# A change to a kernel

A Trainium2 kernel in Tile for eight cores. Each change is traced through the code before it is run; then its result is given, and at the end why.

## The inputs

From the reference program:

~~~python
kernel_name = 'mk_seq_postln_d1_jaxref_r8_f10af3'
~~~

The reference program's inputs, by name, type and shape, before any split over the cores:

~~~text
L0_attn_x: bfloat16 [4, 512, 128]
L0_attn_W_qkv: bfloat16 [384, 128]
L0_attn_W_out: bfloat16 [128, 128]
L0_ffn_gate_w: bfloat16 [64, 128]
L0_ffn_gate_bias: bfloat16 [64]
L0_ffn_Wg: bfloat16 [64, 88, 128]
L0_ffn_Wu: bfloat16 [64, 88, 128]
L0_ffn_Wd: bfloat16 [64, 128, 88]
L0_ffn_Sg: bfloat16 [176, 128]
L0_ffn_Su: bfloat16 [176, 128]
L0_ffn_Sd: bfloat16 [128, 176]
~~~

## The kernel

This version passes the check below.

~~~python
import numpy as np
import ml_dtypes
import concourse.bass as bass
from concourse import mybir
F32 = mybir.dt.float32
BF = mybir.dt.bfloat16
F16 = mybir.dt.float16
ACT = mybir.ActivationFunctionType
ALU = mybir.AluOpType
CORES = ("core_a", "core_b", "hbm")
SC = 0.0625
DEN_MIN = 1e-6 * (8.0 ** 0.5) * SC
def input_shard_spec():
    return {
        "L0_attn_x": (("core_a", "core_b"), None, None),
        "L0_ffn_Wg": (CORES, None, None),
        "L0_ffn_Wu": (CORES, None, None),
        "L0_ffn_Wd": (CORES, None, None),
        "L0_ffn_Sg": (CORES, None),
        "L0_ffn_Su": (CORES, None),
        "L0_ffn_Sd": (None, CORES),
    }
def _tables():
    p = np.arange(128)
    causal = (p[:, None] <= p[None, :]) * SC
    head = (p[:, None] // 8 == np.arange(16)[None, :]) * SC
    blk = np.repeat(head[:, :, None], 9, axis=2).reshape(128, 144)
    jm = (p[:, None] // 8 % 4 == np.arange(4)[None, :]).astype(np.float32)
    fl = np.tile(np.array([[0.0, 1.0]], np.float32), (128, 1))
    c32 = np.concatenate([jm, fl], axis=1).astype(np.float32)
    tab = np.concatenate([causal.astype(np.float16), blk.astype(np.float16),
                          np.ascontiguousarray(c32).view(np.float16)], axis=1)
    e2 = np.zeros((65, 8, 128))
    for c in range(8):
        for r in range(120):
            e2[8 * c + r % 8, c, r] = 1.0
        e2[64, c, 120:] = 1.0
    return np.ascontiguousarray(tab), e2.reshape(65, 1024).astype(ml_dtypes.bfloat16)
def kernel(tc, ins, outs):
    nc = tc.nc
    PE, DVE, ACTE, POOL, SP = nc.tensor, nc.vector, nc.scalar, nc.gpsimd, nc.sync
    ins = {k: v[tuple(slice(None) for _ in v.shape)] for k, v in ins.items()}
    out = outs[0][:, :, :]
    tab_np, e2_np = _tables()
    tab_d = nc.inline_tensor(tab_np, "ctab")
    e2_d = nc.inline_tensor(e2_np, "e2tab")
    x_d = ins["L0_attn_x"]
    from contextlib import ExitStack
    with ExitStack() as es:
        cst = es.enter_context(tc.sbuf_pool(name="cst", bufs=1))
        wk = es.enter_context(tc.sbuf_pool(name="wk", bufs=1))
        rot = es.enter_context(tc.sbuf_pool(name="rot", bufs=6))
        ps = es.enter_context(tc.psum_pool(name="ps", bufs=7))
        pacc = es.enter_context(tc.psum_pool(name="pacc", bufs=1))
        def bank(dt=F32):
            return ps.tile([128, 512 if dt == F32 else 1024], dt, name="bank", tag="bank")
        wA = wk.tile([128, 8, 1152], BF, name="wA")
        wB = wk.tile([128, 8, 1152], BF, name="wB")
        every = wk.tile([128, 8, 256], BF, name="every")
        cc = es.enter_context(tc.collective(replica_groups=[list(range(8))],
                                            shared_outs=[wA[:], wB[:], every[:]], sems=3))
        es.enter_context(tc.manual_schedule())
        def send(k, dst, src):
            n = cc.remote_dma_broadcast_einops(dst[:], src, remote_sem=cc.sems[k], repeat="R p f -> S p R f")
            cc.wait_inc(cc.sems[k], n, acquire=[dst[:]])
        xs = wk.tile([128, 4, 128], BF, name="xs")
        wq = wk.tile([128, 3, 128], BF, name="wq")
        natG = wk.tile([128, 768], BF, name="natG")
        natU = wk.tile([128, 768], BF, name="natU")
        natD = wk.tile([128, 768], BF, name="natD")
        tab = cst.tile([128, 284], F16, name="tab")
        wo = wk.tile([128, 128], BF, name="wo")
        gw = wk.tile([64, 128], BF, name="gw")
        gbias = cst.tile([128, 64], BF, name="gbias")
        e2 = cst.tile([65, 8, 128], BF, name="e2")
        SP.dma_start(out=xs[:], in_=x_d[0].rearrange("(c p) e -> p c e", p=128))
        ACTE.dma_start(out=wq[:], in_=ins["L0_attn_W_qkv"].rearrange("(s o) e -> o s e", o=128))
        DVE.memset(natG[96:128, :], 0.0)
        DVE.memset(natU[96:128, :], 0.0)
        DVE.memset(natD[:], 0.0)
        gu = []
        for nat, w, s in ((natG, "L0_ffn_Wg", "L0_ffn_Sg"), (natU, "L0_ffn_Wu", "L0_ffn_Su")):
            W = ins[w].rearrange("e i h -> e (i h)")
            S = ins[s].rearrange("i h -> (i h)")
            gu.append([(nat[0:112, :], W[:, 0:14 * 768].rearrange("e (i f) -> i e f", i=14)),
                       (nat[112:120, 0:512], W[:, 14 * 768:88 * 128]),
                       (nat[120:123, :], S[0:3 * 768].rearrange("(r f) -> r f", r=3)),
                       (nat[123:124, 0:512], S[3 * 768:22 * 128].rearrange("(r f) -> r f", r=1))])
        for k in range(4):
            SP.dma_start(out=gu[0][k][0], in_=gu[0][k][1])
            ACTE.dma_start(out=gu[1][k][0], in_=gu[1][k][1])
            if k == 0:
                SP.dma_start(out=tab[:], in_=tab_d[:, :])
        SP.dma_start(out=wo[:], in_=ins["L0_attn_W_out"])
        SP.dma_start(out=gw[:], in_=ins["L0_ffn_gate_w"])
        SP.dma_start(out=gbias[:], in_=ins["L0_ffn_gate_bias"].partition_broadcast(128))
        SP.dma_start(out=e2[:], in_=e2_d[:, :].rearrange("k (c r) -> k c r", c=8))
        ACTE.preload_act_table(ACT.Exp)
        idb = cst.tile([128, 128], BF, name="idb")
        idh = cst.tile([128, 128], F16, name="idh")
        idf = cst.tile([128, 128], F32, name="idf")
        neg = cst.tile([128, 128], BF, name="neg")
        def ident(t):
            POOL.memset(t[:], 0.0)
            POOL.affine_select(out=t[:], in_=t[:], compare_op=ALU.not_equal, fill=1.0,
                               base=0, pattern=[[-1, 128]], channel_multiplier=1)
        ident(idb)
        nD = natD[:].rearrange("h (e i) -> h e i", e=8)
        POOL.dma_start(out=nD[:, :, 0:88], in_=ins["L0_ffn_Wd"].rearrange("e h i -> h e i"))
        POOL.dma_start(out=nD[:, 0:3, 90:96], in_=ins["L0_ffn_Sd"][:, 0:18].rearrange("h (r t) -> h r t", t=6))
        POOL.dma_start(out=nD[:, 3, 90:94], in_=ins["L0_ffn_Sd"][:, 18:22])
        POOL.memset(neg[:], 0.0)
        POOL.affine_select(out=neg[:], in_=neg[:], compare_op=ALU.is_ge, fill=-1.0e30,
                           base=0, pattern=[[1, 128]], channel_multiplier=-1)
        POOL.tensor_copy(idh[:], idb[:])
        ident(idf)
        ones = cst.tile([1, 128], BF, name="ones")
        mone = cst.tile([128, 1], F32, name="mone")
        V = wk.tile([128, 4, 16, 9], F16, name="V")
        DVE.memset(ones[:], 1.0)
        DVE.memset(mone[:], -1.0)
        DVE.memset(V[:, :, :, 8:9], 1.0)
        one512 = ones[:].unsqueeze(1).to_broadcast([1, 4, 128])
        one256 = ones[:].unsqueeze(1).to_broadcast([1, 2, 128])
        half_pe = PE.partition_id() % 2
        half_dv = DVE.partition_id() % 2
        xT = wk.tile([128, 512], BF, name="xT")
        wqT = wk.tile([128, 384], BF, name="wqT")
        pb = bank(BF)
        for c in range(4):
            PE.transpose(pb[:, c * 128:(c + 1) * 128], xs[:, c, :], idb[:])
        DVE.tensor_copy(xT[:], pb[:, 0:512])
        pb = bank(BF)
        for c in range(3):
            PE.transpose(pb[:, c * 128:(c + 1) * 128], wq[:, c, :], idb[:])
        ACTE.copy(wqT[:], pb[:, 0:384])
        own = xT[:, bass.ds(half_pe * 256, 256)]
        pqk = bank()
        PE.matmul(pqk[:].rearrange("p (a b) -> p a b", b=128), lhsT=ones[:], rhs=one512, start=True, stop=False,
                  skip_group_check=True)
        PE.matmul(pqk[:, 0:256], lhsT=wqT[:, 0:128], rhs=own, start=False, stop=False, skip_group_check=True)
        PE.matmul(pqk[:, 256:512], lhsT=wqT[:, 128:256], rhs=own, start=False, stop=True, skip_group_check=True)
        qkT = wk.tile([128, 512], F16, name="qkT")
        eqk = wk.tile([128, 512], F32, name="eqk")
        ACTE.activation(eqk[:], pqk[:], ACT.Exp, bias=mone[:])
        DVE.scalar_tensor_tensor(qkT[:], eqk[:], 1.0, pqk[:], op0=ALU.min, op1=ALU.max)
        jm = tab[:, 272:280].bitcast(F32)
        fl = tab[:, 280:284].bitcast(F32)
        qx = wk.tile([128, 4, 256], F16, name="qx")
        for j in range(4):
            eng = DVE if j < 2 else POOL
            eng.tensor_scalar(qx[:, j, :], qkT[:, 0:256], jm[:, j:j + 1], None, op0=ALU.mult)
        K = wk.tile([128, 4, 128], F16, name="K")
        for g in (1, 0):
            pkv = bank()
            for c in range(2):
                if g == 0:
                    lt = xT[:, c * 128:(c + 1) * 128]
                else:
                    lt = xT[:, bass.ds(half_pe * 256 + c * 128, 128)]
                PE.matmul(pkv[:, c * 256:(c + 1) * 256], lhsT=lt, rhs=wqT[:, 128:384], start=(c == 0), stop=False,
                          skip_group_check=True)
                PE.matmul(pkv[:, c * 256:c * 256 + 128], lhsT=ones[:], rhs=ones[:],
                          start=False, stop=(c == 1), skip_group_check=True)
            pv = pkv[:].rearrange("p (c s d) -> p c s d", c=2, s=2)
            ek = rot.tile([128, 2, 128], F32, name="ek")
            ACTE.activation(ek[:], pv[:, :, 0, :], ACT.Exp, bias=mone[:])
            DVE.scalar_tensor_tensor(K[:, 2 * g:2 * g + 2, :], ek[:], 1.0, pv[:, :, 0, :], op0=ALU.min, op1=ALU.max)
            ACTE.copy(V[:, 2 * g:2 * g + 2, :, 0:8], pv[:, :, 1, :].rearrange("p c (h d) -> p c h d", h=16))
        ACTE.preload_act_table(ACT.Silu)
        mineA = wk.tile([128, 3, 384], BF, name="mineA")
        mineB = wk.tile([128, 3, 384], BF, name="mineB")
        def wtrans(w, nat):
            pb = bank(BF)
            for t in range(6):
                if w < 2:
                    src = nat[:, t * 128:(t + 1) * 128]
                else:
                    src = natP[:, t, :]
                PE.transpose(pb[:, t * 128:(t + 1) * 128], src, idb[:])
            return pb
        att = [wk.tile([128, 4, 4, 128], F16, name=f"att{c}") for c in range(2)]
        causal4 = tab[:, 0:128].unsqueeze(1).to_broadcast([128, 4, 128])
        neg4 = neg[:].unsqueeze(1).to_broadcast([128, 4, 128])
        def scores(c, r):
            on_act = r % 2 == 1
            pa = bank()
            pa3 = pa[:].rearrange("p (j l) -> p j l", j=4)
            if on_act:
                PE.matmul(pa3, lhsT=idb[:], rhs=neg4, start=True, stop=False)
            PE.matmul(pa3, lhsT=qkT[32 * r:32 * r + 32, 256 + c * 128:256 + (c + 1) * 128],
                      rhs=qx[32 * r:32 * r + 32, :, c * 128:(c + 1) * 128], start=not on_act, stop=True)
            if on_act:
                ACTE.activation(att[c][:, r], pa3, ACT.Relu, scale=SC)
            else:
                DVE.tensor_tensor(att[c][:, r], pa3, causal4, op=ALU.mult)
        natP = wk.tile([128, 6, 128], BF, name="natP")
        for a in (0, 3):
            POOL.tensor_copy(natP[:, a:a + 3, :].rearrange("h t (i e) -> h t i e", e=8),
                             natD[:].rearrange("h (e i t) -> h t i e", e=8, t=6)[:, a:a + 3])
        pG = wtrans(0, natG)
        ACTE.copy(mineA[:, 0], pG[:, 0:384])
        pU = wtrans(1, natU)
        ACTE.copy(mineA[:, 1], pU[:, 0:384])
        pD = wtrans(2, natD)
        ACTE.copy(mineA[:, 2], pD[:, 0:384])
        send(0, wA, mineA[:].rearrange("p w f -> p (w f)"))
        for r in range(4):
            scores(0, r)
        DVE.tensor_copy(mineB[:, 0], pG[:, 384:768])
        DVE.tensor_copy(mineB[:, 1], pU[:, 384:768])
        DVE.tensor_copy(mineB[:, 2], pD[:, 384:768])
        send(1, wB, mineB[:].rearrange("p w f -> p (w f)"))
        flag = cst.tile([128, 1], F32, name="flag")
        DVE.tensor_copy(flag[:], fl[:, bass.ds(half_dv, 1)])
        smask = cst.tile([128, 288], F16, name="smask")
        DVE.tensor_scalar(smask[:, 0:144], tab[:, 128:272], flag[:], None, op0=ALU.mult)
        DVE.tensor_copy(smask[:, 144:288], tab[:, 128:272])
        pS = bank()
        Vf = V[:].rearrange("p c h d -> p c (h d)")
        PE.matmul(pS[:, 0:144], lhsT=K[:, 0, :], rhs=Vf[:, 0, :], start=True, stop=False, skip_group_check=True)
        PE.matmul(pS[:, 0:144], lhsT=K[:, 1, :], rhs=Vf[:, 1, :], start=False, stop=False, skip_group_check=True)
        PE.matmul(pS[:, 144:288], lhsT=K[:, 2, :], rhs=Vf[:, 2, :], start=False, stop=True, skip_group_check=True)
        S = wk.tile([128, 288], F16, name="S")
        DVE.tensor_tensor(S[:], pS[:, 0:288], smask[:], op=ALU.mult)
        for r in range(4):
            scores(1, r)
        pb = bank(BF)
        PE.transpose(pb[:, 0:128], wo[:], idb[:])
        PE.transpose(pb[:, 128:192], gw[:], idb[0:64, 0:64])
        woT = wk.tile([128, 128], F16, name="woT")
        gwT = wk.tile([128, 64], F32, name="gwT")
        ACTE.copy(woT[:], pb[:, 0:128])
        ACTE.copy(gwT[:], pb[:, 128:192])
        pn = bank()
        for c in range(2):
            qc = qkT[:, c * 128:(c + 1) * 128]
            po = pn[:, c * 144:(c + 1) * 144]
            PE.matmul(po, lhsT=qc, rhs=S[:, 0:144], start=(c == 0), stop=False, skip_group_check=True)
            if c == 1:
                PE.matmul(po, lhsT=qc, rhs=S[:, 144:288], start=False, stop=False, skip_group_check=True)
            for h in range(16):
                PE.matmul(po[:, h * 9:(h + 1) * 9], lhsT=att[c][:, h // 4, h % 4, :], rhs=V[:, 2 + c, h, :],
                          start=False, stop=(h == 15 and c == 1), skip_group_check=True)
        pnv = pn[:, 0:288].rearrange("p (g d) -> p g d", d=9)
        rden = wk.tile([128, 32], F32, name="rden")
        DVE.tensor_scalar(rden[:], pnv[:, :, 8], DEN_MIN, None, op0=ALU.max)
        DVE.reciprocal(rden[:], rden[:])
        ao = wk.tile([128, 2, 128], F16, name="ao")
        DVE.tensor_tensor(ao[:].rearrange("p c (h d) -> p (c h) d", d=8), pnv[:, :, 0:8],
                          rden[:].unsqueeze(2).to_broadcast([128, 32, 8]), op=ALU.mult)
        pb = ps.tile([128, 1024], F16, name="bank16", tag="bank")
        for c in range(2):
            PE.transpose(pb[:, c * 128:(c + 1) * 128], ao[:, c, :], idh[:])
        aoT = wk.tile([128, 256], F16, name="aoT")
        DVE.tensor_copy(aoT[:], pb[:, 0:256])
        py = bank()
        for c in range(2):
            PE.matmul(py[:, c * 128:(c + 1) * 128], lhsT=aoT[:, c * 128:(c + 1) * 128], rhs=woT[:],
                      start=True, stop=True)
        mhalf = cst.tile([128, 2], F32, name="mhalf")
        POOL.memset(mhalf[:], -0.5)
        def layernorm(y, dst, nm):
            st = wk.tile([128, 2, 6], F32, name=nm + "st")
            mv = wk.tile([128, 2, 2], F32, name=nm + "mv")
            for c in range(2):
                DVE.bn_stats(st[:, c, :], y[c])
            for c in range(2):
                DVE.bn_aggr(mv[:, c, :], st[:, c, :])
            rs = wk.tile([128, 2], F32, name=nm + "rs")
            DVE.tensor_scalar(rs[:], mv[:, :, 1], 1e-5, None, op0=ALU.add)
            POOL.tensor_tensor(rs[:], rs[:], mhalf[:], op=ALU.pow)
            for c in range(2):
                DVE.tensor_scalar(dst[:, c, :], y[c], mv[:, c, 0:1], rs[:, c:c + 1],
                                  op0=ALU.subtract, op1=ALU.mult)
        y1 = wk.tile([128, 2, 128], F32, name="y1")
        DVE.tensor_tensor(y1[:], py[:, 0:256].rearrange("p (c e) -> p c e", c=2),
                          xs[:, bass.ds(half_dv * 2, 2), :], op=ALU.add)
        x1 = wk.tile([128, 2, 128], F32, name="x1")
        layernorm([y1[:, 0, :], y1[:, 1, :]], x1, "n1")
        pf = bank()
        for c in range(2):
            PE.transpose(pf[:, c * 128:(c + 1) * 128], x1[:, c, :], idf[:])
        xb = wk.tile([128, 256], BF, name="xb")
        xf = wk.tile([128, 256], F32, name="xf")
        ACTE.copy(xb[:], pf[:, 0:256])
        DVE.tensor_copy(xf[:], pf[:, 0:256])
        pO = pacc.tile([128, 256], F32, name="pO")
        pairs = []
        for buf in (wA, wB):
            tl = [(c, t) for c in range(8) for t in range(3)]
            for k in range(0, 24, 2):
                pairs.append((buf[:].rearrange("p c (w t r) -> p c w t r", w=3, t=3), tl[k:k + 2]))
        n = len(pairs)
        ms = wk.tile([128, n, 512], BF, name="ms")
        rwx = wk.tile([128, 8, 256], BF, name="rwx")
        gu_banks = {}
        def gu_mm(i):
            W, tl = pairs[i]
            pg, pu = bank(), bank()
            for w, pp in ((0, pg), (1, pu)):
                for k, (c, t) in enumerate(tl):
                    PE.matmul(pp[:, k * 256:(k + 1) * 256], lhsT=W[:, c, w, t, :], rhs=xb[:], start=True, stop=True)
            gu_banks[i] = (pg, pu)
        def act_part(i, evac):
            pg, pu = gu_banks[i]
            s = rot.tile([128, 512], BF, name="s")
            ACTE.activation(s[:], pg[:], ACT.Silu)
            u = pu
            if evac:
                u = rot.tile([128, 512], BF, name="u")
                ACTE.copy(u[:], pu[:])
            gu_banks[i] = (s, u)
        def mul_part(i, eng):
            s, u = gu_banks.pop(i)
            eng.tensor_tensor(ms[:, i, :], s[:], u[:], op=ALU.mult)
        hs = {}
        def hh_part(i, eng):
            W, tl = pairs[i]
            c0, c1 = tl[0][0], tl[1][0]
            hh = rot.tile([128, 2, 256], BF, name="hh")
            r2 = rwx[:, c0, :].unsqueeze(1).to_broadcast([128, 2, 256]) if c0 == c1 else rwx[:, c0:c1 + 1, :]
            eng.tensor_tensor(hh[:], ms[:, i, :].rearrange("p (k t) -> p k t", k=2), r2, op=ALU.mult)
            hs[i] = hh
        def down(i):
            W, tl = pairs[i]
            hh = hs.pop(i)
            for k, (c, t) in enumerate(tl):
                hv = hh[:, k, :].rearrange("p (t b) -> p b t", b=2)
                for b in range(2):
                    PE.matmul(pO[:, b * 128:(b + 1) * 128], lhsT=hv[:, b, :], rhs=W[:, c, 2, t, :],
                              start=False, stop=(i == n - 1 and k == 1 and b == 1), skip_group_check=True)
        pl = bank()
        sc = wk.tile([128, 2, 64], F32, name="sc")
        th = wk.tile([128, 2, 64], F32, name="th")
        gb2 = cst.tile([128, 64], F32, name="gb2")
        sf = wk.tile([128, 2, 64], F32, name="sf")
        m8 = wk.tile([128, 16, 8], F32, name="m8")
        gs = wk.tile([128, 2, 8], F32, name="gs")
        g8 = wk.tile([128, 2, 8], F32, name="g8")
        gr = wk.tile([128, 2, 8], F32, name="gr")
        mk = wk.tile([128, 2, 64], F32, name="mk")
        t8 = wk.tile([128, 2, 8], F32, name="t8")
        tr = wk.tile([128, 2, 64], F32, name="tr")
        sel = wk.tile([128, 2, 64], F32, name="sel")
        ws = wk.tile([128, 2], F32, name="ws")
        rw = wk.tile([128, 2, 64], BF, name="rw")
        rwT = wk.tile([65, 256], BF, name="rwT")
        POOL.memset(rwT[64:65, :], 1.0)
        sfg = sf[:].rearrange("p c (g e) -> p (c g) e", e=8)
        def r_router():
            for c in range(2):
                PE.matmul(pl[:, c * 64:(c + 1) * 64], lhsT=xf[:, c * 128:(c + 1) * 128], rhs=gwT[:],
                          start=True, stop=True)
            for b in range(2):
                PE.matmul(pO[:, b * 128:(b + 1) * 128], lhsT=xf[:].rearrange("p (t b) -> p b t", b=2)[:, b, :],
                          rhs=idf[:], start=(b == 0), stop=False, skip_group_check=True)
            ACTE.activation(th[:], pl[:, 0:128].rearrange("p (c e) -> p c e", c=2), ACT.Tanh, scale=0.5)
        def r0():
            DVE.tensor_scalar(sc[:], th[:], 0.5, 0.5, op0=ALU.mult, op1=ALU.add)
            DVE.tensor_tensor(sf[:], sc[:], gbias[:].unsqueeze(1).to_broadcast([128, 2, 64]), op=ALU.add)
        def r1():
            for g in range(16):
                DVE.max(out=m8[:, g, :], in_=sfg[:, g, :])
        def r2():
            DVE.tensor_tensor(gs[:].rearrange("p c g -> p (c g)"), m8[:, :, 0], m8[:, :, 1], op=ALU.add)
        def r3():
            for c in range(2):
                DVE.max(out=g8[:, c, :], in_=gs[:, c, :])
        def r4():
            DVE.memset(g8[:, :, 4:8], -3.0e38)
            for c in range(2):
                DVE.match_replace(out=gr[:, c, :], in_to_replace=g8[:, c, :], in_values=gs[:, c, :],
                                  imm_value=-1.0e38)
        def r5():
            DVE.scalar_tensor_tensor(mk[:].rearrange("p c (g e) -> p (c g) e", e=8),
                                     gr[:].rearrange("p c g -> p (c g)").unsqueeze(2).to_broadcast([128, 16, 8]),
                                     -1.0e38, sfg, op0=ALU.is_equal, op1=ALU.mult)
        def r6():
            for c in range(2):
                DVE.max(out=t8[:, c, :], in_=mk[:, c, :])
        def r7():
            for c in range(2):
                DVE.match_replace(out=tr[:, c, :], in_to_replace=t8[:, c, :], in_values=mk[:, c, :],
                                  imm_value=-1.0e38)
        def r8():
            for c in range(2):
                DVE.scalar_tensor_tensor(sel[:, c, :], tr[:, c, :], -1.0e38, sc[:, c, :], op0=ALU.is_equal,
                                         op1=ALU.mult, accum_out=ws[:, c:c + 1])
        def r9():
            DVE.tensor_scalar(ws[:], ws[:], 1e-20, None, op0=ALU.add)
        def r10():
            DVE.reciprocal(ws[:], ws[:])
        def r11():
            for c in range(2):
                DVE.tensor_scalar(rw[:, c, :], sel[:, c, :], ws[:, c:c + 1], 2.5, op0=ALU.mult, op1=ALU.mult)
        def r12():
            pb = bank(BF)
            for c in range(2):
                PE.transpose(pb[0:64, c * 128:(c + 1) * 128], rw[:, c, :], idb[:])
            DVE.tensor_copy(rwT[0:64, :], pb[0:64, 0:256])
        def r13(q):
            pe = bank()
            for k in range(2):
                PE.matmul(pe[:, k * 256:(k + 1) * 256], lhsT=e2[:, 2 * q + k, :], rhs=rwT[:], start=True, stop=True)
            (ACTE.copy if q % 2 else DVE.tensor_copy)(rwx[:, 2 * q:2 * q + 2, :].rearrange("p c t -> p (c t)"), pe[:])
        gu_mm(0)
        r_router()
        act_part(0, True)
        mul_part(0, POOL)
        r0()
        steps = [[r1, r2], [r3, r4], [r5, r6], [r7, r8], [r9, r10, r11]]
        for i in range(1, 6):
            gu_mm(i)
            act_part(i, True)
            mul_part(i, POOL)
            for f in steps[i - 1]:
                f()
        gu_mm(6)
        act_part(6, False)
        r12()
        gu_mm(7)
        act_part(7, False)
        mul_part(6, DVE)
        for q in range(4):
            r13(q)
        mul_part(7, DVE)
        done = 0
        for i in range(8, n):
            gu_mm(i)
            ev = i % 2 == 0
            act_part(i, ev)
            mul_part(i, DVE)
            for _ in range(2 if done + 2 < i else 1):
                if done < i - 1:
                    hh_part(done, POOL if done % 2 == 0 else DVE)
                    down(done)
                    done += 1
        while done < n:
            hh_part(done, DVE)
            down(done)
            done += 1
        fin = wk.tile([128, 2, 128], BF, name="fin")
        layernorm([pO[:, 0:128], pO[:, 128:256]], fin, "n2")
        send(2, every, fin[:].rearrange("p c e -> p (c e)"))
        of = out.rearrange("b t e -> (b t) e").rearrange("(r p b) e -> p r (b e)", r=8, b=2)
        SP.dma_start(out=of, in_=every[:])
~~~

## The check

Each version is built for the chip and then run in the instruction-level simulator with its race detector on. The run must end, and the outputs must be finite and agree with the reference within bounds. A version can fail by a data race, a semaphore race, a deadlock, NaN or inf, wrong values, a read of memory that it has not written, or a refusal by the build. The simulator fills memory that was never written with NaN and refuses most reads of bytes that still belong to an earlier tile. Tile gives a tile its slot at its first write; tiles of one tag take their slots in the order in which the code first writes them, while other ready work may be reordered; a deadlock over slots is found when the kernel is built.

## Change 1, to the kernel above

~~~diff
--- before.py
+++ after.py
@@ -54,11 +54,12 @@
         pacc = es.enter_context(tc.psum_pool(name="pacc", bufs=1))
         def bank(dt=F32):
             return ps.tile([128, 512 if dt == F32 else 1024], dt, name="bank", tag="bank")
-        wA = wk.tile([128, 8, 1152], BF, name="wA")
-        wB = wk.tile([128, 8, 1152], BF, name="wB")
+        wA = wk.tile([128, 8, 768], BF, name="wA")
+        wB = wk.tile([128, 8, 768], BF, name="wB")
+        wD = wk.tile([128, 8, 768], BF, name="wD")
         every = wk.tile([128, 8, 256], BF, name="every")
         cc = es.enter_context(tc.collective(replica_groups=[list(range(8))],
-                                            shared_outs=[wA[:], wB[:], every[:]], sems=3))
+                                            shared_outs=[wA[:], wD[:], wB[:], every[:]], sems=4))
         es.enter_context(tc.manual_schedule())
         def send(k, dst, src):
             n = cc.remote_dma_broadcast_einops(dst[:], src, remote_sem=cc.sems[k], repeat="R p f -> S p R f")
@@ -73,7 +74,7 @@
         gw = wk.tile([64, 128], BF, name="gw")
         gbias = cst.tile([128, 64], BF, name="gbias")
         e2 = cst.tile([65, 8, 128], BF, name="e2")
-        SP.dma_start(out=xs[:], in_=x_d[0].rearrange("(c p) e -> p c e", p=128))
+        SP.dma_start(out=xs[:], in_=x_d[0].rearrange("(p c) e -> p c e", p=128))
         ACTE.dma_start(out=wq[:], in_=ins["L0_attn_W_qkv"].rearrange("(s o) e -> o s e", o=128))
         DVE.memset(natG[96:128, :], 0.0)
         DVE.memset(natU[96:128, :], 0.0)
@@ -86,16 +87,21 @@
                        (nat[112:120, 0:512], W[:, 14 * 768:88 * 128]),
                        (nat[120:123, :], S[0:3 * 768].rearrange("(r f) -> r f", r=3)),
                        (nat[123:124, 0:512], S[3 * 768:22 * 128].rearrange("(r f) -> r f", r=1))])
-        for k in range(4):
-            SP.dma_start(out=gu[0][k][0], in_=gu[0][k][1])
-            ACTE.dma_start(out=gu[1][k][0], in_=gu[1][k][1])
-            if k == 0:
-                SP.dma_start(out=tab[:], in_=tab_d[:, :])
+        def ld(eng, w, k):
+            eng.dma_start(out=gu[w][k][0], in_=gu[w][k][1])
+        ld(ACTE, 1, 0)
+        ACTE.preload_act_table(ACT.Exp)
+        ld(SP, 0, 0)
+        SP.dma_start(out=tab[:], in_=tab_d[:, :])
+        ld(SP, 0, 1)
+        ld(SP, 1, 1)
+        for w in range(2):
+            for k in (2, 3):
+                ld(SP, w, k)
         SP.dma_start(out=wo[:], in_=ins["L0_attn_W_out"])
         SP.dma_start(out=gw[:], in_=ins["L0_ffn_gate_w"])
         SP.dma_start(out=gbias[:], in_=ins["L0_ffn_gate_bias"].partition_broadcast(128))
         SP.dma_start(out=e2[:], in_=e2_d[:, :].rearrange("k (c r) -> k c r", c=8))
-        ACTE.preload_act_table(ACT.Exp)
         idb = cst.tile([128, 128], BF, name="idb")
         idh = cst.tile([128, 128], F16, name="idh")
         idf = cst.tile([128, 128], F32, name="idf")
@@ -122,19 +128,21 @@
         DVE.memset(V[:, :, :, 8:9], 1.0)
         one512 = ones[:].unsqueeze(1).to_broadcast([1, 4, 128])
         one256 = ones[:].unsqueeze(1).to_broadcast([1, 2, 128])
-        half_pe = PE.partition_id() % 2
         half_dv = DVE.partition_id() % 2
-        xT = wk.tile([128, 512], BF, name="xT")
         wqT = wk.tile([128, 384], BF, name="wqT")
         pb = bank(BF)
         for c in range(4):
             PE.transpose(pb[:, c * 128:(c + 1) * 128], xs[:, c, :], idb[:])
-        DVE.tensor_copy(xT[:], pb[:, 0:512])
+        pbt = pb[:, 0:512].rearrange("p (c t) -> p t c", c=4)
+        xo = wk.tile([128, 256], BF, name="xo")
+        xp = wk.tile([128, 256], BF, name="xp")
+        DVE.tensor_copy(xo[:].rearrange("p (t c) -> p t c", c=4), pbt[:, bass.ds(half_dv * 64, 64), :])
+        DVE.tensor_copy(xp[:].rearrange("p (t c) -> p t c", c=4), pbt[:, 0:64, :])
         pb = bank(BF)
         for c in range(3):
             PE.transpose(pb[:, c * 128:(c + 1) * 128], wq[:, c, :], idb[:])
         ACTE.copy(wqT[:], pb[:, 0:384])
-        own = xT[:, bass.ds(half_pe * 256, 256)]
+        own = xo[:]
         pqk = bank()
         PE.matmul(pqk[:].rearrange("p (a b) -> p a b", b=128), lhsT=ones[:], rhs=one512, start=True, stop=False,
                   skip_group_check=True)
@@ -148,16 +156,15 @@
         fl = tab[:, 280:284].bitcast(F32)
         qx = wk.tile([128, 4, 256], F16, name="qx")
         for j in range(4):
-            eng = DVE if j < 2 else POOL
-            eng.tensor_scalar(qx[:, j, :], qkT[:, 0:256], jm[:, j:j + 1], None, op0=ALU.mult)
+            if j < 2:
+                DVE.tensor_scalar(qx[:, j, :], qkT[:, 0:256], jm[:, j:j + 1], None, op0=ALU.mult)
+            else:
+                ACTE.activation(qx[:, j, :], qkT[:, 0:256], ACT.Copy, scale=jm[:, j:j + 1])
         K = wk.tile([128, 4, 128], F16, name="K")
         for g in (1, 0):
             pkv = bank()
             for c in range(2):
-                if g == 0:
-                    lt = xT[:, c * 128:(c + 1) * 128]
-                else:
-                    lt = xT[:, bass.ds(half_pe * 256 + c * 128, 128)]
+                lt = (xp, xo)[g][:, c * 128:(c + 1) * 128]
                 PE.matmul(pkv[:, c * 256:(c + 1) * 256], lhsT=lt, rhs=wqT[:, 128:384], start=(c == 0), stop=False,
                           skip_group_check=True)
                 PE.matmul(pkv[:, c * 256:c * 256 + 128], lhsT=ones[:], rhs=ones[:],
@@ -167,9 +174,7 @@
             ACTE.activation(ek[:], pv[:, :, 0, :], ACT.Exp, bias=mone[:])
             DVE.scalar_tensor_tensor(K[:, 2 * g:2 * g + 2, :], ek[:], 1.0, pv[:, :, 0, :], op0=ALU.min, op1=ALU.max)
             ACTE.copy(V[:, 2 * g:2 * g + 2, :, 0:8], pv[:, :, 1, :].rearrange("p c (h d) -> p c h d", h=16))
-        ACTE.preload_act_table(ACT.Silu)
-        mineA = wk.tile([128, 3, 384], BF, name="mineA")
-        mineB = wk.tile([128, 3, 384], BF, name="mineB")
+        mines = [wk.tile([128, 768], BF, name=f"mine{k}") for k in range(3)]
         def wtrans(w, nat):
             pb = bank(BF)
             for t in range(6):
@@ -182,12 +187,15 @@
         att = [wk.tile([128, 4, 4, 128], F16, name=f"att{c}") for c in range(2)]
         causal4 = tab[:, 0:128].unsqueeze(1).to_broadcast([128, 4, 128])
         neg4 = neg[:].unsqueeze(1).to_broadcast([128, 4, 128])
+        sbanks = {}
+        def premask(c, r):
+            pa = bank()
+            PE.matmul(pa[:].rearrange("p (j l) -> p j l", j=4), lhsT=idb[:], rhs=neg4, start=True, stop=False)
+            sbanks[c, r] = pa
         def scores(c, r):
-            on_act = r % 2 == 1
-            pa = bank()
+            on_act = (c, r) in sbanks
+            pa = sbanks[c, r] if on_act else bank()
             pa3 = pa[:].rearrange("p (j l) -> p j l", j=4)
-            if on_act:
-                PE.matmul(pa3, lhsT=idb[:], rhs=neg4, start=True, stop=False)
             PE.matmul(pa3, lhsT=qkT[32 * r:32 * r + 32, 256 + c * 128:256 + (c + 1) * 128],
                       rhs=qx[32 * r:32 * r + 32, :, c * 128:(c + 1) * 128], start=not on_act, stop=True)
             if on_act:
@@ -198,19 +206,29 @@
         for a in (0, 3):
             POOL.tensor_copy(natP[:, a:a + 3, :].rearrange("h t (i e) -> h t i e", e=8),
                              natD[:].rearrange("h (e i t) -> h t i e", e=8, t=6)[:, a:a + 3])
+        premask(0, 1)
+        premask(0, 3)
         pG = wtrans(0, natG)
-        ACTE.copy(mineA[:, 0], pG[:, 0:384])
+        scores(0, 0)
+        scores(0, 1)
+        scores(0, 2)
+        scores(0, 3)
         pU = wtrans(1, natU)
-        ACTE.copy(mineA[:, 1], pU[:, 0:384])
+        ACTE.copy(mines[0][:, 0:384], pG[:, 0:384])
+        DVE.tensor_copy(mines[0][:, 384:768], pU[:, 0:384])
+        send(0, wA, mines[0][:])
+        premask(1, 1)
+        premask(1, 3)
+        scores(1, 0)
+        scores(1, 1)
         pD = wtrans(2, natD)
-        ACTE.copy(mineA[:, 2], pD[:, 0:384])
-        send(0, wA, mineA[:].rearrange("p w f -> p (w f)"))
-        for r in range(4):
-            scores(0, r)
-        DVE.tensor_copy(mineB[:, 0], pG[:, 384:768])
-        DVE.tensor_copy(mineB[:, 1], pU[:, 384:768])
-        DVE.tensor_copy(mineB[:, 2], pD[:, 384:768])
-        send(1, wB, mineB[:].rearrange("p w f -> p (w f)"))
+        DVE.tensor_copy(mines[1][:], pD[:, 0:768])
+        send(1, wD, mines[1][:])
+        scores(1, 2)
+        scores(1, 3)
+        ACTE.copy(mines[2][:, 0:384], pG[:, 384:768])
+        ACTE.copy(mines[2][:, 384:768], pU[:, 384:768])
+        send(2, wB, mines[2][:])
         flag = cst.tile([128, 1], F32, name="flag")
         DVE.tensor_copy(flag[:], fl[:, bass.ds(half_dv, 1)])
         smask = cst.tile([128, 288], F16, name="smask")
@@ -223,8 +241,6 @@
         PE.matmul(pS[:, 144:288], lhsT=K[:, 2, :], rhs=Vf[:, 2, :], start=False, stop=True, skip_group_check=True)
         S = wk.tile([128, 288], F16, name="S")
         DVE.tensor_tensor(S[:], pS[:, 0:288], smask[:], op=ALU.mult)
-        for r in range(4):
-            scores(1, r)
         pb = bank(BF)
         PE.transpose(pb[:, 0:128], wo[:], idb[:])
         PE.transpose(pb[:, 128:192], gw[:], idb[0:64, 0:64])
@@ -242,6 +258,11 @@
             for h in range(16):
                 PE.matmul(po[:, h * 9:(h + 1) * 9], lhsT=att[c][:, h // 4, h % 4, :], rhs=V[:, 2 + c, h, :],
                           start=False, stop=(h == 15 and c == 1), skip_group_check=True)
+        py = bank()
+        for c in range(2):
+            PE.matmul(py[:, c * 128:(c + 1) * 128], lhsT=xo[:, c * 128:(c + 1) * 128], rhs=idb[:],
+                      start=(c == 0), stop=False, skip_group_check=True)
+        ACTE.preload_act_table(ACT.Silu)
         pnv = pn[:, 0:288].rearrange("p (g d) -> p g d", d=9)
         rden = wk.tile([128, 32], F32, name="rden")
         DVE.tensor_scalar(rden[:], pnv[:, :, 8], DEN_MIN, None, op0=ALU.max)
@@ -254,10 +275,9 @@
             PE.transpose(pb[:, c * 128:(c + 1) * 128], ao[:, c, :], idh[:])
         aoT = wk.tile([128, 256], F16, name="aoT")
         DVE.tensor_copy(aoT[:], pb[:, 0:256])
-        py = bank()
         for c in range(2):
             PE.matmul(py[:, c * 128:(c + 1) * 128], lhsT=aoT[:, c * 128:(c + 1) * 128], rhs=woT[:],
-                      start=True, stop=True)
+                      start=False, stop=(c == 1), skip_group_check=True)
         mhalf = cst.tile([128, 2], F32, name="mhalf")
         POOL.memset(mhalf[:], -0.5)
         def layernorm(y, dst, nm):
@@ -273,11 +293,8 @@
             for c in range(2):
                 DVE.tensor_scalar(dst[:, c, :], y[c], mv[:, c, 0:1], rs[:, c:c + 1],
                                   op0=ALU.subtract, op1=ALU.mult)
-        y1 = wk.tile([128, 2, 128], F32, name="y1")
-        DVE.tensor_tensor(y1[:], py[:, 0:256].rearrange("p (c e) -> p c e", c=2),
-                          xs[:, bass.ds(half_dv * 2, 2), :], op=ALU.add)
         x1 = wk.tile([128, 2, 128], F32, name="x1")
-        layernorm([y1[:, 0, :], y1[:, 1, :]], x1, "n1")
+        layernorm([py[:, 0:128], py[:, 128:256]], x1, "n1")
         pf = bank()
         for c in range(2):
             PE.transpose(pf[:, c * 128:(c + 1) * 128], x1[:, c, :], idf[:])
@@ -290,13 +307,14 @@
         for buf in (wA, wB):
             tl = [(c, t) for c in range(8) for t in range(3)]
             for k in range(0, 24, 2):
-                pairs.append((buf[:].rearrange("p c (w t r) -> p c w t r", w=3, t=3), tl[k:k + 2]))
+                pairs.append((buf[:].rearrange("p c (w t r) -> p c w t r", w=2, t=3), tl[k:k + 2],
+                              0 if buf is wA else 3))
         n = len(pairs)
         ms = wk.tile([128, n, 512], BF, name="ms")
         rwx = wk.tile([128, 8, 256], BF, name="rwx")
         gu_banks = {}
         def gu_mm(i):
-            W, tl = pairs[i]
+            W, tl, tb = pairs[i]
             pg, pu = bank(), bank()
             for w, pp in ((0, pg), (1, pu)):
                 for k, (c, t) in enumerate(tl):
@@ -316,19 +334,19 @@
             eng.tensor_tensor(ms[:, i, :], s[:], u[:], op=ALU.mult)
         hs = {}
         def hh_part(i, eng):
-            W, tl = pairs[i]
+            W, tl, tb = pairs[i]
             c0, c1 = tl[0][0], tl[1][0]
             hh = rot.tile([128, 2, 256], BF, name="hh")
             r2 = rwx[:, c0, :].unsqueeze(1).to_broadcast([128, 2, 256]) if c0 == c1 else rwx[:, c0:c1 + 1, :]
             eng.tensor_tensor(hh[:], ms[:, i, :].rearrange("p (k t) -> p k t", k=2), r2, op=ALU.mult)
             hs[i] = hh
         def down(i):
-            W, tl = pairs[i]
+            W, tl, tb = pairs[i]
             hh = hs.pop(i)
             for k, (c, t) in enumerate(tl):
                 hv = hh[:, k, :].rearrange("p (t b) -> p b t", b=2)
                 for b in range(2):
-                    PE.matmul(pO[:, b * 128:(b + 1) * 128], lhsT=hv[:, b, :], rhs=W[:, c, 2, t, :],
+                    PE.matmul(pO[:, b * 128:(b + 1) * 128], lhsT=hv[:, b, :], rhs=wD[:, c, (tb + t) * 128:(tb + t + 1) * 128],
                               start=False, stop=(i == n - 1 and k == 1 and b == 1), skip_group_check=True)
         pl = bank()
         sc = wk.tile([128, 2, 64], F32, name="sc")
@@ -404,44 +422,51 @@
             for k in range(2):
                 PE.matmul(pe[:, k * 256:(k + 1) * 256], lhsT=e2[:, 2 * q + k, :], rhs=rwT[:], start=True, stop=True)
             (ACTE.copy if q % 2 else DVE.tensor_copy)(rwx[:, 2 * q:2 * q + 2, :].rearrange("p c t -> p (c t)"), pe[:])
+        EARLY = 9
         gu_mm(0)
         r_router()
         act_part(0, True)
         mul_part(0, POOL)
-        r0()
-        steps = [[r1, r2], [r3, r4], [r5, r6], [r7, r8], [r9, r10, r11]]
-        for i in range(1, 6):
+        steps = {1: [r0, r1], 2: [r2, r3, r4], 3: [r5, r6], 4: [r7, r8], 5: [r9, r10], 6: [r11]}
+        for i in range(1, EARLY):
             gu_mm(i)
-            act_part(i, True)
-            mul_part(i, POOL)
-            for f in steps[i - 1]:
+            if i == 7:
+                r12()
+            y = i < 6
+            act_part(i, y)
+            for f in steps.get(i, []):
                 f()
-        gu_mm(6)
-        act_part(6, False)
-        r12()
-        gu_mm(7)
-        act_part(7, False)
-        mul_part(6, DVE)
+            mul_part(i, POOL if y else DVE)
         for q in range(4):
             r13(q)
-        mul_part(7, DVE)
-        done = 0
-        for i in range(8, n):
+        done, sent, have = 0, 0, EARLY
+        def hh_some(k):
+            nonlocal done
+            for _ in range(k):
+                if done < have:
+                    hh_part(done, POOL if done % 3 == 2 else DVE)
+                    done += 1
+        hh_some(1)
+        for i in range(EARLY, n):
             gu_mm(i)
-            ev = i % 2 == 0
-            act_part(i, ev)
+            while sent < done - 1:
+                down(sent)
+                sent += 1
+            act_part(i, i % 2 == 0)
+            hh_some(1)
             mul_part(i, DVE)
-            for _ in range(2 if done + 2 < i else 1):
-                if done < i - 1:
-                    hh_part(done, POOL if done % 2 == 0 else DVE)
-                    down(done)
-                    done += 1
+            have = i + 1
+            hh_some(1 if i % 3 else 0)
         while done < n:
-            hh_part(done, DVE)
-            down(done)
-            done += 1
+            hh_some(2)
+            while sent < done - 1:
+                down(sent)
+                sent += 1
+        while sent < n:
+            down(sent)
+            sent += 1
         fin = wk.tile([128, 2, 128], BF, name="fin")
         layernorm([pO[:, 0:128], pO[:, 128:256]], fin, "n2")
-        send(2, every, fin[:].rearrange("p c e -> p (c e)"))
+        send(3, every, fin[:].rearrange("p c e -> p (c e)"))
         of = out.rearrange("b t e -> (b t) e").rearrange("(r p b) e -> p r (b e)", r=8, b=2)
         SP.dma_start(out=of, in_=every[:])
~~~

### Trace

1. The hunks in order.
 - wA and wB shrink to [128,8,768], wD is added, sems=4, and shared_outs has four buffers.
 - xs is loaded as `(p c)`. The weight loads are reordered and the Exp preload is earlier.
 - xT becomes xo and xp; half_pe goes.
 - qx j=2,3 move from Pool to ScalarE `ACT.Copy`.
 - K/V take lhsT from xp or xo.
 - mineA/mineB become mines[0..2].
 - scores splits into premask and scores through `sbanks`, and the bank order changes.
 - The residual goes into py by matmul, y1 goes, and the Silu preload is later.
 - pairs become triples, and down reads wD.
 - The main loop is rewritten with EARLY, done, sent and have.
 - The last send uses semaphore 3.

2. Token order. xs[p,c] now holds token 4p+c, so transpose c puts token 4t+c at pb column c*128+t. `pbt` is the view (t c). xo column 4t+c reads pbt[half*64+t, c], which is token half*256+4t+c: column 0 is token 0 or 256, column 255 is 255 or 511. xp column j is token j. These equal the old `half_pe*256` and `0:256` slices. The bf16 PSUM read starts at byte 0 or 128, aligned to its element. Order holds.

3. Does any reader still want the old xs layout? The y1 add, which read `xs[:, bass.ds(half_dv * 2, 2), :]`, is deleted. Only the transposes read xs. No half_pe or xT use remains.

4. Residual in py. The matmul with lhsT=xo[:,c block] and rhs=idb gives x[token, e]. c=0 has start=True and clears the bank's bits; c=1 has start=False, finds columns 128..255 clear and overwrites. Both aoT matmuls have start=False and add. The Trainium skill's PSUM page states exactly this: a clear bit overwrites, a set bit accumulates. No other matmul with start targets py in between; ao's transposes go to another bank. layernorm then reads py with one PSUM input per VectorE instruction. Values agree with the old add.

5. qx on ScalarE. `scale=jm[:, j:j+1]` is an fp32 [128,1] SBUF operand; the ScalarE page allows a per-partition scale pointer. Input qkT is F16, output F16 in SBUF. jm starts at byte 544, a multiple of four. tab is loaded by the SP queue before use under Tile's dependency. All four qx slices are written before scores reads them.

6. Loads. Pairs issued: (1,0), (0,0), (0,1), (1,1), (0,2), (0,3), (1,2), (1,3): all eight, each once. The memsets of rows 96..127 still precede them in code, so they are ordered by write-after-write, and columns 512:768 of the short rows stay zero.

7. Bank slots, seven. First writes: x pb 1, wq pb 2, pqk 3, pkv 4 and 5, premask(0,1) 6, premask(0,3) 7, pG 8, scores(0,0) 9, scores(0,2) 10, pU 11, premask(1,1) 12, premask(1,3) 13, scores(1,0) 14, pD 15, scores(1,2) 16. Can pD be stuck? pG is last read by `ACTE.copy(mines[2][:, 0:384], pG[:, 384:768])`, behind the Relu of scores(1,3), itself behind pD on TensorE. A fixed rotation by seven would hand pD the slot of pG and close a cycle. Tile's slots come from a free pool, however: when pD is first written, the tiles not released by earlier code are pG, pU and premask(1,3), with (0,0), (0,2), (1,1) and (1,0) released by readers already issued. Four slots are available, so the cycle does not form under that rule. This place carries the residual risk.

8. At pG: tile 1's readers are the xo and xp copies, earlier on VectorE. Pending then are the two premasks; their finishing matmuls follow on TensorE without needing more than pG and one bank. scores(0,0) to (0,3) then drain. Closed.

9. Premask groups. start=True, stop=False on each tile, finished later by scores with start=False, stop=True. The transposes in between write different banks, so nothing clears the bits. Keys (0,1), (0,3), (1,1), (1,3) match the old `r % 2 == 1`. Each is readied before its scores call.

10. Sends. mines[0] gets pG and pU columns 0:384, mines[2] columns 384:768, and mines[1] all 768 of pD (1536 bytes, one bank). View `w=2, t=3` puts G at w=0, U at w=1. down reads wD at (tb+t)*128, with tb=0 for wA and 3 for wB, which is the old split of D. Semaphores 0, 1, 2, 3 serve wA, wD, wB and every, one wait each, with dst acquired. Sizes: wA+wB was 36,864 bytes and the three buffers are 36,864; mines 4,608 as before. pU is read by VectorE and ScalarE; Tile's bank tracker orders two engines on one bank.

11. Router steps. r0,r1 at i=1; r2..r4 at 2; r5,r6 at 3; r7,r8 at 4; r9,r10 at 5; r11 at 6; r12 at 7 after rw is written. r13 after i=8 reads rwT, whose row 64 has its memset. mul on Pool only for i<6, where evac gives SBUF s and u; for 6..8 VectorE reads u from PSUM. Banks at i=7: pg, pu, pb, fine.

12. Main loop. After hh_some(1), done=1. i=9: sent 0, done 2. i=10: down(0), done 4. i=11: down 1,2, done 6. i=16: done 14. i=20: done 21. i=21: first call finds 21<21 false, stays 21. i=22: 23. i=23: down runs up to sent=22, the first call is false at have=23, then done=24. The tail sends down(22) and down(23), with stop at i=23. have=i before mul_part(i) keeps hh from reading unwritten ms. hh tiles outstanding reach three of six slots, and each reused slot's down is already issued. `nonlocal done` binds to the kernel's local. Closed.

13. Weighing. No certain fault was met. The riskiest new access is pD's bank while pG is held; free-pool allocation with at most four live tiles closes it. Second is the ScalarE Copy with pointer scale, which the ScalarE page's operand rule permits. The forecast is a pass.

Verdict before the run: it passes the check (chance of passing: 80 in 100).

### Result

The version passed the check.

## Why change 1 passed

A near version read memory that it had not written, or went out of bounds:

~~~text
concourse.bass_interp.WorkerFailure: Worker process crashed during simulation: 4 (exit code 1), 5 (exit code 1), 6 (exit code 1), 7 (exit code 1)
Worker 4 raised RuntimeError: Attempt to read data for sbuf tensor ms_382 (id: 57) accessed memory that's uninitialized
(The other workers' errors are in this exception's `raised`, and on stderr.)
~~~

From that version to this one:

~~~diff
--- before.py
+++ after.py
@@ -440,9 +440,9 @@
         for q in range(4):
             r13(q)
-        done, sent = 0, 0
+        done, sent, have = 0, 0, EARLY
         def hh_some(k):
             nonlocal done
             for _ in range(k):
-                if done < n:
+                if done < have:
                     hh_part(done, POOL if done % 3 == 2 else DVE)
                     done += 1
@@ -456,4 +456,5 @@
             hh_some(1)
             mul_part(i, DVE)
+            have = i + 1
             hh_some(1 if i % 3 else 0)
         while done < n:
@@ -467,5 +468,5 @@
         fin = wk.tile([128, 2, 128], BF, name="fin")
         layernorm([pO[:, 0:128], pO[:, 128:256]], fin, "n2")
-        send(2, every, fin[:].rearrange("p c e -> p (c e)"))
+        send(3, every, fin[:].rearrange("p c e -> p (c e)"))
         of = out.rearrange("b t e -> (b t) e").rearrange("(r p b) e -> p r (b e)", r=8, b=2)
         SP.dma_start(out=of, in_=every[:])
~~~

The place most easily broken is the interleaving of `hh_some` with `mul_part`. `hh_part(i, eng)` reads `ms[:, i, :]`, which only `mul_part(i, ...)` writes. The rewritten loop calls `hh_some(1)` before `mul_part(i, DVE)` and can call it again after, so `done` gains up to two per trip while the products gain one.

`if done < have:` keeps it right: `have` starts at `EARLY` (9) and becomes `i + 1` only after `mul_part(i, DVE)`. By hand, `done` is 21 after trip 20; at trip 21 the first call is refused, because product 21 is not yet written.

The near version tested `done < n`. At trip 21 it would emit `hh_part(21, ...)` ahead of `mul_part(21, DVE)`, a read of a slice of `ms` that no earlier instruction had written. Its message says exactly that: `sbuf tensor ms_382`, "uninitialized". The index 21 comes from the code; the message does not print it. Tile's own dependencies come from the accesses recorded so far, so by them a read waits only for writes already emitted.

That version also sent `every` with `send(2, ...)`, the slot already used for `wB`. What that alone would do is not run; the message concerns `ms`.

On a chip. No chip run of this version is shown, and a pass in the simulator leaves that open.

The trace in hindsight. The forecast was right. Step 12 decided it, with the refusal at trip 21 and `have` named as the guard.

Step 12's numbers recount correctly: `done` is 2, 4, 6, 14 and 21 after trips 9, 10, 11, 16 and 20. Its "hh tiles outstanding reach three of six slots" holds too: `done` minus `sent` peaks at three, for example 6 against 3 after trip 11 and 23 against 20 after trip 22.

The pass settles step 7's slot doubt, which rested on free-pool allocation, when the kernel is built, and step 13's ScalarE Copy scale doubt in the simulator.

To carry over. When a software-pipelined loop is rewritten so that a consumer can advance faster than its producer, run both counters by hand to the trip where they meet, and check that the guard is raised only after the producing write is emitted.
